# A change to a kernel

A Trainium2 kernel in raw Bass. Each change is traced through the code before it is run; then its result is given, and at the end why.

## The inputs

From the reference program:

~~~python
kernel_name = 'mk_macaron_d4_jaxref_r8_d9d932'
~~~

The reference program's inputs, by name, type and shape:

~~~text
L0_attn_x: float32 [4, 512, 128]
L0_attn_qkv_w: float32 [384, 128]
L0_attn_qkv_b: float32 [384]
L0_attn_proj_w: float32 [128, 128]
L0_attn_proj_b: float32 [128]
L0_attn_rel_pos_emb: float32 [255, 128]
L0_ffn_gate_w: float32 [8, 128]
L0_ffn_w1: float32 [8, 128, 512]
L0_ffn_b1: float32 [8, 512]
L0_ffn_w2: float32 [8, 512, 128]
L0_ffn_b2: float32 [8, 128]
L1_attn_Wq1: float32 [64, 128]
L1_attn_Wk1: float32 [64, 128]
L1_attn_Wq2: float32 [128, 128]
L1_attn_Wk2: float32 [128, 128]
L1_attn_Wv: float32 [128, 128]
L1_attn_Wo: float32 [128, 128]
L1_attn_bo: float32 [128]
L1_ffn_gate_weight: float32 [8, 128]
L1_ffn_w_gate: float32 [8, 64, 128]
L1_ffn_w_up: float32 [8, 64, 128]
L1_ffn_w_down: float32 [8, 128, 64]
L1_ffn_ws_gate: float32 [128, 128]
L1_ffn_ws_up: float32 [128, 128]
L1_ffn_ws_down: float32 [128, 128]
L2_attn_W_in: float32 [128, 256]
L2_attn_b_in: float32 [256]
L2_attn_W_out: float32 [128, 128]
L2_attn_b_out: float32 [128]
L2_ffn_w_gate: float32 [8, 128]
L2_ffn_w_in: float32 [8, 512, 128]
L2_ffn_w_out: float32 [8, 128, 512]
L3_attn_ln_gamma: float32 [128]
L3_attn_ln_beta: float32 [128]
L3_attn_W_qkv: float32 [384, 128]
L3_attn_b_qkv: float32 [384]
L3_attn_W_out: float32 [128, 128]
L3_attn_b_out: float32 [128]
L3_ffn_wg: float32 [128, 8]
L3_ffn_w1: float32 [8, 128, 512]
L3_ffn_b1: float32 [8, 512]
L3_ffn_w2: float32 [8, 512, 128]
L3_ffn_b2: float32 [8, 128]
~~~

## The kernel

This version passes the check below. Parts that the changes do not touch are left out, as marked.

~~~python
from contextlib import ExitStack
import concourse.bass as bass
from concourse import mybir
from concourse.bass import IndirectOffsetOnAxis
F32 = mybir.dt.float32
BF16 = mybir.dt.bfloat16
F16 = mybir.dt.float16
U32 = mybir.dt.uint32
ALU = mybir.AluOpType
ACT = mybir.ActivationFunctionType
AX = mybir.AxisListType.X
P = 128
B, T, D = 4, 512, 128
TOKENS = B * T
TILES = TOKENS // P
GROUP = T // P
E = 8
HID = 512
CH = HID // P
HEADS, HD = 16, 8
EPS = 1e-5
CAP0 = -(-5 * TOKENS // (4 * E))
CAP3 = 2 * -(-TOKENS // E)
# ... lines 24 to 29 stand in the diff
        return g.spent[-1][1]
    return sem
def clear_semaphores(g, kept=()):
    g.nc.clear_and_free_semaphores([s for name, s in g.spent if name not in kept])
    g.nc.all_engine_barrier(sem_only=True)
    g.spent[:] = [(name, s) for name, s in g.spent if name in kept]
def keep_clock(g, pe, bank, times):
    for _ in range(times):
        g.nc.tensor.matmul(bank[:], g.identb[:], g.identb[:, None, :].to_broadcast([P, GROUP, P]), start=True, stop=True)
class LayerNormSems:
    def __init__(self, sem, twice=False, gate=None):
        self.stats, self.moments, self.var_eps = sem("ln_stats"), sem("ln_moments"), sem("ln_var_eps")
        self.rstd, self.xn = sem("ln_rstd"), sem("ln_rows")
        self.xnt_psum, self.xnt = sem("ln_rows_transposed"), sem("ln_columns")
        self.twice = twice
        self.gate = gate
        if gate is not None:
            self.logits_psum, self.logits = sem("ln_logits_psum"), sem("ln_logits")
# ... lines 48 to 79 stand in the diff
        self.var, self.rstd = sb("ln_var_pair", [P, 2, TILES]), sb("ln_rstd_pair", [P, 2, TILES])
        self.factor, self.shift = sb("ln_factor", [P, TILES]), sb("ln_shift", [P, TILES])
    def stats(self, v, b):
        g, nc, s, cols = self.g, self.g.nc, self.s, slice(GROUP * b, GROUP * (b + 1))
        ln_tile_stats(g, v, s, b)
        v.wait_ge(s.stats, GROUP * (b + 1))
        for i in range(GROUP * b, GROUP * (b + 1)):
            nc.vector.bn_aggr(g.moments[:, i, :], g.stats[:, i, :]).then_inc(s.moments, 1)
        v.wait_ge(s.moments, GROUP * (b + 1))
        nc.vector.tensor_scalar(self.var[:, 0, cols], g.moments[:, cols, 1], EPS, None, ALU.add).then_inc(s.var_eps, 1)
        nc.vector.tensor_scalar(self.var[:, 1, cols], g.moments[:, cols, 1], 1.0 + EPS, EPS * EPS, ALU.mult, ALU.add
                                ).then_inc(s.inner_var, 1)
    def roots(self, pool, b):
        g, s, cols = self.g, self.s, slice(GROUP * b, GROUP * (b + 1))
        pool.wait_ge(s.var_eps, b + 1)
        pool.wait_ge(s.inner_var, b + 1)
        g.nc.gpsimd.tensor_tensor(self.rstd[:, :, cols], self.var[:, :, cols],
                                  g.neg_half[:, None, cols].to_broadcast([P, 2, GROUP]), ALU.pow).then_inc(s.rstd, 1)
    def rows(self, v, b):
        g, nc, s, cols = self.g, self.g.nc, self.s, slice(GROUP * b, GROUP * (b + 1))
        v.wait_ge(s.rstd, b + 1)
        for i in range(GROUP * b, GROUP * (b + 1)):
            nc.vector.tensor_scalar(g.xn[:, i, 0:D], g.x[:, i, :], g.moments[:, i, 0:1], self.rstd[:, 1, i:i + 1],
                                    ALU.subtract, ALU.mult).then_inc(s.xn, 1)
        nc.vector.tensor_scalar(self.factor[:, cols], self.rstd[:, 0, cols], 1.0, None, ALU.add).then_inc(s.affine, 1)
        nc.vector.scalar_tensor_tensor(self.shift[:, cols], g.moments[:, cols, 0], -1.0, self.rstd[:, 0, cols],
                                       ALU.mult, ALU.mult).then_inc(s.affine, 1)
    def residual(self, act, b):
        g, s = self.g, self.s
        act.wait_ge(s.xn, GROUP * (b + 1))
        act.wait_ge(s.affine, 2 * (b + 1))
        for i in range(GROUP * b, GROUP * (b + 1)):
# ... lines 112 to 121 stand in the diff
    act.wait_ge(s.xnt_psum, b + 1)
    dst = g.xnt[:, b * T:(b + 1) * T]
    if s.twice:
        g.nc.scalar.activation(dst, bank[:], ACT.Identity, bias=g.gamma_beta[:, 1:2], scale=g.gamma_beta[:, 0:1]
                               ).then_inc(s.xnt, 1)
    else:
        g.nc.scalar.copy(dst, bank[:]).then_inc(s.xnt, 1)
def ln_logits(g, pe, s, b, bank):
    if s.gate is None:
        return
    pe.wait_ge(s.xnt, b + 1)
    for j in range(GROUP):
        i = GROUP * b + j
        mm = g.nc.tensor.matmul(bank[:, j * E:(j + 1) * E], g.xnt[:, i * P:(i + 1) * P], s.gate, start=True, stop=True)
    mm.then_inc(s.logits_psum, 1)
def ln_copy_logits(g, act, s, b, bank):
    if s.gate is None:
        return
    act.wait_ge(s.logits_psum, b + 1)
    g.nc.scalar.copy(g.logits[:, GROUP * b:GROUP * (b + 1), :],
                     bank[:, 0:GROUP * E].rearrange("p (t e) -> p t e", e=E)).then_inc(s.logits, 1)
def ln_columns_and_logits(g, act, s, groups, banks):
    for b in groups:
        ln_columns(g, act, s, b, banks(b))
        if b - 1 in groups:
            ln_copy_logits(g, act, s, b - 1, banks(b - 1))
    ln_copy_logits(g, act, s, groups[-1], banks(groups[-1]))
def ln_transpose_and_logits(g, pe, s, groups, banks):
    for b in groups:
        ln_transpose(g, pe, s, b, banks(b))
# ... lines 152 to 159 left out
def zero_returned(g, queue, half):
    rows = g.returned[half * TOKENS:(half + 1) * TOKENS, :]
    queue.dma_start(rows.rearrange("(p j) d -> p j d", p=P),
                    g.untaken[:, None, 0:D].to_broadcast([P, TILES, D])).then_inc(g.returned_zeroed, 16)
class Lead:
    def __init__(self, g, beside, routing):
# ... lines 166 to 170 left out
        self.ln = LayerNormSems(sem, gate=g.gates[:, 0, :])
        self.rank_bank = g.bank[4:8]
        self.steps = 0
    def sync(self, sp):
# ... lines 175 to 180 left out
        sp.dma_start(g.gamma_beta[:], g.a["l3_gamma_beta"]).then_inc(self.small_loaded, 16)
# ... lines 182 to 185 left out
        g, ln = self.g, self.ln
# ... lines 187 to 204 left out
    def scalar(self, act):
        g = self.g
        act.wait_ge(self.masked, 6)
        g.nc.scalar.copy(g.xn[:, :, D], g.token[:, 0:TILES]).then_inc(self.numbered, 1)
# ... lines 209 to 211 left out
    def vector(self, v):
        g, nc, ln, routing = self.g, self.g.nc, self.ln, self.routing
        nc.vector.memset(g.neg_half[:], -0.5)
# ... lines 215 to 227 left out
        for b in range(B + 1):
            if b < B:
                v.wait_ge(ln.logits, b + 1)
# ... lines 231 to 238 left out
    def gpsimd(self, pool, near):
        g, nc, beside = self.g, self.g.nc, self.beside
        after = lambda ins: self.after(pool, ins)
        nc.gpsimd.memset(g.ident[:], 0.0).then_inc(self.ident_made, 1)
        pool.wait_ge(self.ident_made, 1)
        nc.gpsimd.affine_select(out=g.ident[:], in_=g.ident[:], compare_op=ALU.not_equal, fill=1.0,
                                base=0, pattern=[[-1, P]], channel_multiplier=1).then_inc(self.ident_made, 1)
        pool.wait_ge(self.ident_made, 2)
        after(nc.gpsimd.tensor_copy(g.identb[:], g.ident[:]))
        after(nc.gpsimd.tensor_copy(beside.identh[:], g.ident[:]))
        after(nc.gpsimd.memset(g.onesb[:], 1.0))
        after(nc.gpsimd.affine_select(out=g.uptob[:], in_=g.onesb[:], compare_op=ALU.is_ge, fill=0.0,
                                      base=0, pattern=[[1, P]], channel_multiplier=-1))
# ... lines 252 to 257 left out
        for b in range(B):
            self.routing.scatter(pool, 0, b, g.xn, near if b == B - 1 else None)
# ... lines 260 to 266 left out
        after(nc.gpsimd.affine_select(out=g.mask_kq[:], in_=g.mask_kq[:], compare_op=ALU.is_ge, fill=MASKED,
                                      base=0, pattern=[[1, P]], channel_multiplier=-1))
        after(nc.gpsimd.memset(g.mask_qk[:], 0.0))
        after(nc.gpsimd.affine_select(out=g.mask_qk[:], in_=g.mask_qk[:], compare_op=ALU.is_ge, fill=MASKED,
                                      base=0, pattern=[[-1, P]], channel_multiplier=1))
        pool.wait_ge(self.routing.scattered, 16 * TILES)
        for half in range(2):
            for part, unit in enumerate((RelativeBias.UNIT, 1.0)):
                rows = slice(HALF * half + STRIP * part, HALF * half + STRIP * (part + 1))
                after(nc.gpsimd.affine_select(out=beside.flips[rows, :], in_=beside.flips[rows, :], compare_op=ALU.not_equal,
                                              fill=unit, base=1 - STRIP, pattern=[[1, STRIP]], channel_multiplier=1))
            after(nc.gpsimd.memset(beside.qk[HALF * half + STRIP:HALF * (half + 1), :, :], 0.0))
# ... lines 279 to 281 left out
def first_max_step(g, step, scores, best, work, onehot, tie):
# ... lines 283 to 288 left out
    if step == 2:
        return v.tensor_tensor(work, work, g.rev[:, 0:tiles, :], ALU.mult)
# ... lines 291 to 293 left out
class Routing:
# ... lines 295 to 322 left out
    def choose_step(self, v, step, c, b):
        g = self.g
        group = slice(GROUP * b, GROUP * (b + 1))
# ... lines 326 to 367 left out
    def copy_second(self, act, b):
        tiles = slice(GROUP * b, GROUP * (b + 1))
        self.g.nc.scalar.copy(self.g.second_rows[:, tiles, 0:D], self.g.xn[:, tiles, 0:D]).then_inc(self.second_rows_ready, 1)
# ... lines 371 to 392 left out
    def place_second_step(self, v, step, b, bank):
# ... lines 394 to 398 left out
        elif step == 1:
            v.wait_ge(self.chosen[1], b + 1)
            v.wait_ge(self.counted[1], b + 1)
            ops.tensor_tensor(self.pair[:], bank[:, 0:2 * GROUP * E].rearrange("p (h t e) -> p h t e", h=2, e=E),
                              self.hot[:, 1:2, here, :].to_broadcast([P, 2, GROUP, E]), ALU.mult).then_inc(self.taken[1], 1)
# ... lines 404 to 418 left out
    def place_step(self, v, step, b, bank):
# ... lines 420 to 422 left out
        if step == 0:
            v.wait_ge(self.chosen[0], b + 1)
            v.wait_ge(self.counted[0], b + 1)
            ops.tensor_tensor(self.product[:, 0:GROUP, :], bank[:, 0:GROUP * E].rearrange("p (k e) -> p k e", e=E),
                              self.hot[:, 0, mine, :], ALU.mult).then_inc(self.taken[0], 1)
# ... lines 428 to 430 left out
        else:
            ops.scalar_tensor_tensor(self.scatter_i[:, mine], self.rank[:, mine], float(E), self.tie[:, 0, mine],
                                     ALU.mult, ALU.subtract).then_inc(self.slots_ready[0], 1)
# ... lines 434 to 453 left out
def moe_capacity(g, name, routing, routed, w1, b1, w2, b2, last=False, twice=False, gate=None, beside=None, prefetch=None,
# ... lines 455 to 462 left out
    with ExitStack() as ctx:
        sem = semaphores(g, name)
        sb = lambda n, shape, dt=F32: ctx.enter_context(nc.sbuf_tensor(f"{name}_{n}", shape, dt))
        ln = None if last else LayerNormSems(sem, twice, gate)
# ... lines 467 to 489 left out
        logits = g.logits
# ... lines 491 to 516 left out
        through = E - 1 if gather else E
# ... lines 518 to 672 left out
        def _(act):
# ... lines 674 to 682 left out
            def copy_columns(e, i):
                act.wait_ge(dt_psum, e + 1)
                nc.scalar.copy(dt_sb[i][:], xnt_bank[i][:, 0:cap]).then_inc(dt_ready, 1)
            def hidden(e, i):
                for c in range(CH):
                    act.wait_ge(h_psum, CH * e + c + 1)
                    nc.scalar.activation(h_sb[i][:, c, :], h_bank[c][:, 0:cap], ACT.Relu,
                                         bias=b1_sb[:, bass.ds(e * CH + c, 1)]).then_inc(h_ready, 1)
# ... lines 691 to 719 left out
        def _(v):
# ... lines 721 to 739 left out
            if choices == 1:
                nc.vector.tensor_tensor(expd[:], logits[:], best[:, 0, :, None].to_broadcast([P, TILES, E]),
                                        ALU.subtract).then_inc(exp_in, 1)
# ... lines 743 to 745 left out
            else:
                nc.vector.tensor_tensor(expd[:, :, 0], best[:, 1, :], best[:, 0, :], ALU.subtract).then_inc(exp_in, 1)
# ... lines 748 to 816 left out
            def add_rows(b):
                v.wait_ge(returned[b], 16 * choices)
                for c in range(choices):
# ... lines 820 to 827 left out
                    for j in range(GROUP * b, GROUP * (b + 1)):
                        k = c * TILES + j
                        nc.vector.scalar_tensor_tensor(g.x[:, j, :], back[:, k, :], weight[:, k:k + 1],
                                                       g.x[:, j, :], ALU.mult, ALU.add).then_inc(added, 1)
            def add_gathered(b):
# ... lines 833 to 835 left out
                for j in range(GROUP):
                    k = GROUP * b + j
                    nc.vector.scalar_tensor_tensor(g.x[:, k, :], g.bank[2 + b][:, j * D:(j + 1) * D], last_weight[:, 0, k:k + 1],
                                                   g.x[:, k, :], ALU.mult, ALU.add).then_inc(last_added, 1)
            stats = lambda b: twofold.stats(v, b) if twice else ln_stats(g, v, ln, b)
# ... lines 841 to 913 left out
def ffn1(g, name, weights, gate=None, prefetch=None, fill=()):
    nc, a = g.nc, g.a
    routed, chunks = 4, FFN_CHUNKS
    with ExitStack() as ctx:
        sem = semaphores(g, name)
        sb = lambda n, shape, dt=F32: ctx.enter_context(nc.sbuf_tensor(f"{name}_{n}", shape, dt))
        ln = LayerNormSems(sem, gate=gate)
# ... lines 921 to 924 left out
        xnt = g.xnt
# ... lines 926 to 1000 left out
        def _(act):
            nc.scalar.activation(scores[:], g.logits[:], ACT.Sigmoid).then_inc(scores_done, 1)
            def copy_combine(half):
                act.wait_ge(turned, half + 1)
# ... lines 1005 to 1023 left out
        def _(v):
# ... lines 1025 to 1045 left out
            nc.vector.tensor_tensor(part(2), combine[:], part(1), ALU.subtract).then_inc(weights_ready, 1)
            def add(b):
                v.wait_ge(y_psum, b + 1)
                rows = g.x[:, GROUP * b:GROUP * (b + 1), :].rearrange("p t d -> p (t d)")
                nc.vector.scalar_tensor_tensor(rows, y_bank[:], 0.5, rows, ALU.mult, ALU.add).then_inc(summed, 1)
                v.wait_ge(summed, b + 1)
            m = 0
            for k, (b, c) in enumerate(units):
                v.wait_ge(silu_done, k + 1)
                v.wait_ge(u_psum, k + 1)
                dst = hid[:, b % 2, c, :]
                if c == 0 and b >= 2:
                    v.wait_ge(y_psum, b - 1)
                if c < routed:
                    if k >= 2:
                        v.wait_ge(hidden, k - 1)
                    nc.vector.tensor_tensor(prod[:, k % 2, :], silu[:, k % 2, :], u_bank[k % 2][:],
                                            ALU.mult).then_inc(gated, 1)
# ... lines 1064 to 1066 left out
                    nc.vector.tensor_tensor(dst, prod[:, k % 2, :], cb_bank[:], ALU.mult).then_inc(hidden, 1)
                else:
                    nc.vector.tensor_tensor(dst, silu[:, k % 2, :], u_bank[k % 2][:], ALU.mult).then_inc(hidden, 1)
# ... lines 1070 to 1083 left out
class ExpertProducts:
# ... lines 1085 to 1092 left out
    def load(self, sp, e):
        a, i, pair = self.g.a, e // 2, slice(2 * CH * (e % 2), 2 * CH * (e % 2 + 1))
        rows = slice(2 * e * HID, 2 * (e + 1) * HID)
        for dst, src in ((self.w_in, a["l2_w_in"]), (self.w_out, a["l2_w_out"])):
            sp.dma_start(dst[:, i, pair, :], src[rows, :].rearrange("(c p) d -> p c d", p=P)).then_inc(self.loaded[i], 16)
# ... lines 1098 to 1105 left out
    def copy(self, act, banks):
        for i in range(2):
            act.wait_ge(self.product, i + 1)
            self.g.nc.scalar.copy(self.products[:, i, :], banks[i][:]).then_inc(self.copied, 1)
def ffn2(g, name, products, gate=None, prefetch=None, routing=None):
    nc, a = g.nc, g.a
    with ExitStack() as ctx:
        sem = semaphores(g, name)
        sb = lambda n, shape, dt=F32: ctx.enter_context(nc.sbuf_tensor(f"{name}_{n}", shape, dt))
        ln = LayerNormSems(sem, gate=gate)
# ... lines 1116 to 1118 left out
        xnt, logits = g.xnt, g.logits
# ... lines 1120 to 1130 left out
        def read(b, u):
            tile, half = u
# ... lines 1133 to 1144 left out
        def _(pe):
# ... lines 1146 to 1152 left out
            for k, (b, u) in enumerate(units):
                i, half = GROUP * b + u[0], u[1]
# ... lines 1155 to 1175 left out
        def _(act):
# ... lines 1177 to 1180 left out
            def scale(b, tile):
                act.wait_ge(y_psum, len(order) * b + order.index((tile, 1)) + 1)
                for e in range(GROUP):
                    nc.scalar.activation(shares[:, b % 2, e, tile, :], bank_of(b, (tile, 1))[:, e * D:(e + 1) * D], ACT.Identity,
                                         scale=weight[:, GROUP * b + tile, GROUP + e:GROUP + e + 1]).then_inc(scaled, 1)
# ... lines 1186 to 1205 left out
        def _(v):
# ... lines 1207 to 1214 left out
            nc.vector.tensor_tensor(delta[:], best[:, 1, :], best[:, 0, :], ALU.subtract).then_inc(exp_in, 1)
# ... lines 1216 to 1248 left out
            def route_first(b):
                v.wait_ge(ln.logits, b + 1)
# ... lines 1251 to 1278 left out
class RecurrenceWeights:
# ... lines 1280 to 1284 left out
    def load(self, sp):
        a = self.g.a
        for dst, src in ((self.win, a["l2_win"]), (self.wout, a["l2_wout"]), (self.bin, a["l2_bin"]),
                         (self.bout, a["l2_bout"].partition_broadcast(P))):
            sp.dma_start(dst[:], src).then_inc(self.loaded, 16)
def recurrence2(g, name, weights, gate):
    nc, a = g.nc, g.a
    with ExitStack() as ctx:
        sem = semaphores(g, name)
        sb = lambda n, shape, dt=F32: ctx.enter_context(nc.sbuf_tensor(f"{name}_{n}", shape, dt))
        ln = LayerNormSems(sem, gate=gate)
# ... lines 1296 to 1298 left out
        xnt = g.xnt
# ... lines 1300 to 1306 left out
        def _(pe):
# ... lines 1308 to 1330 left out
            for b in (B - 2, B - 1):
                ln_logits(g, pe, ln, b - 1, xnt_bank[(b + 1) % 2])
                pe.wait_ge(ln.logits, b - 1)
# ... lines 1334 to 1336 left out
        def _(act):
            for b in range(B):
# ... lines 1339 to 1343 left out
                nc.scalar.activation(sh[:, b % 2, :], hid_bank[b % 2][:], ACT.Sigmoid, bias=bin_sb[:, 1:2]).then_inc(sig, 1)
# ... lines 1345 to 1353 left out
        def _(v):
# ... lines 1355 to 1369 left out
            for b in range(B):
                v.wait_ge(sig, b + 1)
                after(nc.vector.scalar_tensor_tensor(silu[:, b % 2, :], hid_bank[b % 2][:], bin_sb[:, 1:2],
                                                     sh[:, b % 2, :], ALU.add, ALU.mult))
                nc.vector.scalar_tensor_tensor(drive[:, b % 2, :], silu[:, b % 2, :], 0.1, sg[:, b % 2, :],
                                               ALU.mult, ALU.mult).then_inc(used, 1)
# ... lines 1376 to 1378 left out
                nc.vector.tensor_tensor_scan(states[:, b % 2, :], decay[:], drive[:, b % 2, :], 0.0,
                                             ALU.mult, ALU.add).then_inc(scanned, 1)
# ... lines 1381 to 1392 left out
GH = HEADS // GROUPS
# ... lines 1394 to 1398 left out
BIAS_PARTS = 2
# ... lines 1400 to 1406 left out
KR = R1 * R2
# ... lines 1408 to 1412 left out
class RelativeBias:
# ... lines 1414 to 1432 left out
    def load(self, sp):
        a = self.g.a
        for k, src in enumerate((a["l0_rel"], a["l0_rel_back"], a["l0_rel"][P - 1, :].partition_broadcast(P))):
            sp.dma_start(self.tables[:, k, :], src).then_inc(self.loaded, 16)
# ... lines 1437 to 1442 left out
    def sum_heads(self, v):
# ... lines 1444 to 1449 left out
        nc.vector.tensor_tensor(self.sums[:, 0:2, :], self.sums[:, 0:2, :],
                                self.sums[:, 2:3, :].to_broadcast([P, 2, HEADS]), ALU.subtract).then_inc(self.less_last, 1)
        v.wait_ge(self.less_last, 1)
        nc.vector.tensor_scalar(parts[:, self.HI:self.BACK + 1:self.BACK - self.HI, :], self.sums[:, 0:2, :],
                                1.0 / self.UNIT, None, ALU.mult).then_inc(self.split, 1)
        v.wait_ge(self.split, 1)
        nc.vector.scalar_tensor_tensor(self.rest[:], parts[:, self.HI, :], -self.UNIT, self.sums[:, 0, :],
                                       ALU.mult, ALU.add).then_inc(self.split, 1)
# ... lines 1458 to 1463 left out
    def copy_lines(self, act, bank):
        act.wait_ge(self.lines_filled, 3)
        act.wait_ge(self.turned, 1)
        self.g.nc.scalar.copy(self.line[:, P:2 * P], bank.bitcast(F16)[0:self.ROWS, 0:P]).then_inc(self.lined, 1)
# ... lines 1468 to 1470 left out
    def load_tiles(self, sp, step):
        half, part = divmod(step, BIAS_PARTS)
        at = HALF * half + STRIP * part
# ... lines 1474 to 1477 left out
        sp.dma_start(self.kq[at:at + STRIP, :, :], bass.AP(lines, (part * HEADS + half) * self.L + 1, window)
                     ).then_inc(self.tiled, 16)
        if part == 0:
            sp.dma_start(self.qk[at:at + STRIP, :, :], bass.AP(lines, (self.BACK * HEADS + half) * self.L, window)
                         ).then_inc(self.tiled, 16)
class AttentionWeights:
# ... lines 1484 to 1495 left out
    def load(self, sp):
# ... lines 1497 to 1502 left out
        for dst, src in pairs + [(self.wo, part("wo")), (self.bo, part("bo").partition_broadcast(P))]:
            sp.dma_start(dst[:], src).then_inc(self.loaded, 16)
class AttentionStart:
    def __init__(self, g, ctx, name, weights):
        sem = semaphores(g, name)
        sb = lambda n, shape, dt=F32: ctx.enter_context(g.nc.sbuf_tensor(f"{name}_{n}", shape, dt))
        self.g, self.weights, self.scale = g, weights, HD ** -0.5
# ... lines 1510 to 1521 left out
    def scale_bias(self, v):
        v.wait_ge(self.weights.loaded, self.weights.loads)
        self.g.nc.vector.tensor_scalar(self.bq_scaled[:], self.weights.bq[:], self.scale, None, ALU.mult
                                       ).then_inc(self.q_scaled, 1)
    def place_ones(self, pool, i):
        for r in range(2):
            self.g.nc.gpsimd.memset(self.k_op[HALF * r + 32:HALF * (r + 1), i, :, :], -1.0).then_inc(self.ones_placed, 1)
            pool.wait_ge(self.ones_placed, 2 * i + r + 1)
    def zero_values(self, pool, i):
        nc, by_half = self.g.nc, self.values[:].rearrange("p b (c t) h w -> p (b c) (t h) w", c=2)[:, i]
        nc.gpsimd.memset(by_half, 0.0).then_inc(self.values_zeroed, 1)
        pool.wait_ge(self.values_zeroed, 2 * i + 1)
        nc.gpsimd.memset(by_half[:, :, HD:HD + 1], 1.0).then_inc(self.values_zeroed, 1)
        pool.wait_ge(self.values_zeroed, 2 * i + 2)
    def place(self, pool, step):
        if step < RING:
            self.place_ones(pool, step)
        else:
            self.zero_values(pool, step - RING)
    def project(self, pe, ln, banks):
        pe.wait_ge(self.weights.loaded, self.weights.loads)
        pe.wait_ge(ln.xnt, 1)
        for w, bank in zip((self.weights.wq, self.weights.wk), banks):
            self.g.nc.tensor.matmul(bank[:], w[:], self.g.xnt[:, 0:T], start=True, stop=True).then_inc(self.proj, 1)
    def take(self, act, banks):
        nc = self.g.nc
        act.wait_ge(self.q_scaled, 1)
        for side, bias, scale in ((0, self.bq_scaled, self.scale), (1, self.weights.bk, 1.0)):
            act.wait_ge(self.proj, side + 1)
            nc.scalar.activation(self.rest[:, side, :], banks[side][:], ACT.Identity, bias=bias[:, 0:1], scale=scale
                                 ).then_inc(self.taken, 1)
            act.wait_ge(self.taken, side + 1)
            nc.scalar.copy(self.parts[:, side, 0, :], self.rest[:, side, :]).then_inc(self.hi_ready, 1)
    def middle(self, act):
        for side in range(2):
            act.wait_ge(self.rem_ready, side + 1)
            self.g.nc.scalar.copy(self.parts[:, side, 1, :], self.rest[:, side, :]).then_inc(self.mid_ready, 1)
    def remainders(self, pool):
        for side in range(2):
            pool.wait_ge(self.hi_ready, side + 1)
            self.g.nc.gpsimd.tensor_tensor(self.rest[:, side, :], self.rest[:, side, :], self.parts[:, side, 0, :],
                                           ALU.subtract).then_inc(self.rem_ready, 1)
    def low(self, pool):
        for side in range(2):
            pool.wait_ge(self.mid_ready, side + 1)
            self.g.nc.gpsimd.tensor_tensor(self.parts[:, side, 2, :], self.rest[:, side, :], self.parts[:, side, 1, :],
                                           ALU.subtract).then_inc(self.parts_ready, 1)
    def write_side(self, queue, b, side, rows, done):
        dst = self.g.terms[b % 2][side]
        times = ((0, 0, 3), (3, 1, 2), (5, 2, 1)) if side == 0 else ((0, 0, 3), (3, 0, 2), (5, 0, 1))
        for at, part, n in times:
            if side == 0:
                src = self.parts[rows, 0, part:part + 1, :].to_broadcast([rows.stop - rows.start, n, T])
            else:
                src = self.parts[rows, 1, 0:n, :]
            queue.dma_start(dst[at:at + n, rows, :].rearrange("j r t -> r j t"), src).then_inc(done, 16)
# ... lines 1578 to 1584 left out
    def first_operands(self, sp):
        for side in range(2):
            sp.wait_ge(self.parts_ready, side + 1)
            self.write_side(sp, 0, side, slice(0, GROUP_ROWS), self.first_written)
# ... lines 1589 to 1591 left out
    def other_rows(self, sp):
        for side in range(2):
            self.write_side(sp, 0, side, slice(GROUP_ROWS, P), self.other_written)
# ... lines 1595 to 1599 left out
def attention(g, name, kind, weights, gate, bias=None, routing=None, begun=None, queries=None, later=None):
# ... lines 1601 to 1603 left out
    scale = HD ** -0.5 if split else KR ** -0.5
# ... lines 1605 to 1619 left out
    with ExitStack() as ctx:
        sem = semaphores(g, name)
        sb = lambda n, shape, dt=F32: ctx.enter_context(nc.sbuf_tensor(f"{name}_{n}", shape, dt))
        if kind == 0:
            bias_kq, bias_qk, flips = bias
        ln = LayerNormSems(sem, gate=gate)
# ... lines 1626 to 1644 left out
        columns_of = lambda b: g.xnt[:, b * T:(b + 1) * T]
# ... lines 1646 to 1675 left out
        def make_outer(engine, ops, G, side):
# ... lines 1677 to 1680 left out
            for t in range(GROUP):
# ... lines 1682 to 1686 left out
                ins = ops.tensor_tensor(outer[:, G % 2, side, t, :].rearrange("p (r s j) -> p r s j", r=R1, s=R2),
                                        one[:, :, None, :].to_broadcast(wide),
                                        two[:, None, :, :].to_broadcast(wide), ALU.mult)
# ... lines 1690 to 1746 left out
        def _(pe):
            misc_last, other_last = [], []
            def bank_free(last, *reader):
                for s, value in last:
                    pe.wait_ge(s, value)
                last[:] = [reader]
            def crossed_scores(rows, cols, p, u):
                strips = [slice(at, at + STRIP) for at in range(0, P, STRIP)] if kind == 0 else [slice(0, P)]
                own = lambda G: (G % RING, G * X + p * U + u, PAIRS * (G % GROUPS) + p)
                for h in range(2):
                    near, far = slice(HALF * h, HALF * (h + 1)), slice(HALF * (1 - h), HALF * (2 - h))
                    if rows is not None:
# ... lines 1759 to 1761 left out
                    if cols is not None:
                        ci, ck, cpair = own(cols)
                        if ck >= 1:
                            pe.wait_ge(probs_ready, 2 * (ck - 1) + h + 1)
                        if h == 0 and p * U + u == 0:
                            pe.wait_ge(max_loaded[cols % 2], 16 * max_loads * (cols // 2 + 1))
                    c0 = 0
                    for t, s in zip(row_units[u], units[u]):
                        w = width[s]
                        for strip in strips:
                            one = slice(strip.start, strip.stop)
                            if cols is not None:
                                own_rows = slice(near.start, near.start + K_ROWS)
                                key = slice(s * P + one.start, s * P + one.stop)
# ... lines 1776 to 1778 left out
                            if rows is not None:
                                own_rows = slice(far.start, far.start + MAX_AT)
                                query = slice(t * P + one.start, t * P + one.stop)
# ... lines 1782 to 1786 left out
                    for t, s in zip(row_units[u], units[u]) if kind == 0 else ():
                        w = width[s]
                        by = min(2 * P, w)
                        for c in range(STRIPS):
                            one = slice(P - STRIP * (c + 1), P - STRIP * c)
                            if cols is not None:
# ... lines 1793 to 1795 left out
                            if rows is not None:
# ... lines 1797 to 1800 left out
                    if cols is not None:
                        col.then_inc(cols_psum, 1)
                    if rows is not None and h == 1:
                        row.then_inc(rows_psum, 1)
            def rows_unit(G, p, u):
# ... lines 1806 to 1808 left out
                for t in row_units[u]:
                    query, w = slice(t * P, (t + 1) * P), keys_seen[t]
# ... lines 1811 to 1824 left out
            def columns_unit(G, p, u, r):
# ... lines 1826 to 1828 left out
                for s in units[u]:
                    dst = g.psum[:, cols_bank + r, c0:c0 + width[s]]
                    key, query = slice(s * P, (s + 1) * P), slice(first_query[s], T)
                    nc.tensor.matmul(dst, k_op[0:3 * KR, i, 0, j, key], q_op[0:3 * KR, i, 0, j, query],
                                     start=c0 == 0, stop=False, skip_group_check=True)
                    mm = nc.tensor.matmul(dst, k_op[0:K_ROWS1, i, 1, j, key], q_op[0:K_ROWS1, i, 1, j, query],
# ... lines 1835 to 1837 left out
            def context_half(G, x):
                s, half = divmod(x, 2)
                if half == 0:
# ... lines 1841 to 1845 left out
                for j in range(GH):
                    mm = nc.tensor.matmul(o_bank[VW * j:VW * (j + 1), 2 * P * half:2 * P * (half + 1)],
                                          values[:, G // GROUPS % 2, s, GH * (G % GROUPS) + j, :],
                                          probs[:, G % 2, j, offset[s] + 2 * P * half:offset[s] + 2 * P * (half + 1)],
# ... lines 1850 to 1868 left out
            def turn_context(G):
                pe.wait_ge(o_copied, G + 1)
                bank_free(misc_last, t_norm, G + 1)
                for t in range(GROUP):
                    mm = nc.tensor.transpose(misc_bank[:, t * P:(t + 1) * P], context_t[:, t * P:(t + 1) * P], g.ident[:])
                mm.then_inc(t_psum, 1)
            def turn_rows(b):
                pe.wait_ge(t_norm, GROUPS * (b + 1))
                bank_free(misc_last, c_ready, b + 1)
                for t in range(GROUP):
                    mm = nc.tensor.transpose(misc_bank[:, t * P:(t + 1) * P], context[:, t, :], g.ident[:])
                mm.then_inc(c_psum, 1)
            def project_out(b):
                pe.wait_ge(c_ready, b + 1)
                bank_free(misc_last, added, b + 1)
                for t in range(GROUP):
                    mm = nc.tensor.matmul(misc_bank[:, t * D:(t + 1) * D], columns[:, t * P:(t + 1) * P], wo[:],
                                          start=True, stop=True)
                mm.then_inc(y_psum, 1)
            def turn_norm(b):
                bank_free(misc_last, ln.xnt, b + 1)
                ln_transpose(g, pe, ln, b, misc_bank)
            def norm_logits(b):
                if gate is not None:
                    bank_free(misc_last, ln.logits, b + 1)
                    ln_logits(g, pe, ln, b, misc_bank)
            def project_qk(b, side):
                bank_free(misc_last, taken, 2 * b + side + 1)
                nc.tensor.matmul(misc_bank[:], (wq, wk)[side][:], columns_of(b), start=True, stop=True).then_inc(proj, 1)
            def project_values(b):
                bank_free(misc_last, v_ready, b + 1)
                for t in range(GROUP):
                    mm = nc.tensor.matmul(misc_bank[:, t * D:(t + 1) * D], columns_of(b)[:, t * P:(t + 1) * P], wv[:],
                                          start=True, stop=True)
                mm.then_inc(v_psum, 1)
            def first_tiles():
                pe.wait_ge(loaded, weights.loads)
                for t in range(GROUP):
                    nc.tensor.matmul(g.bank[t][:], columns_of(0)[:, t * P:(t + 1) * P], wqk[:], start=True, stop=True
                                     ).then_inc(proj, 1)
            def project_tile(b, t):
                bank_free(misc_last, taken, GROUP * b + t + 1)
                nc.tensor.matmul(misc_bank[:], columns_of(b)[:, t * P:(t + 1) * P], wqk[:], start=True, stop=True
                                 ).then_inc(proj, 1)
            def turn_outer(G, side, bank, last):
                pe.wait_ge(outer_ready[side], G + 1)
                bank_free(last, outer_taken, 2 * G + side + 1)
                for t in range(GROUP):
                    mm = nc.tensor.transpose(bank[:, t * P:(t + 1) * P], outer[:, G % 2, side, t, :], g.ident[:])
                mm.then_inc(outer_psum, 1)
            def split_turn(n, b, q, turn):
                done = 0 <= b - 1 < B
                if turn == 0:
                    if q == 0 and 0 <= b - 2 < B - 1:
                        norm_logits(b - 2)
                    if q == 1 and routing and 0 <= b - 2 < B - 1:
                        bank_free(misc_last, routing.taken[0], b - 1)
# ... lines 1926 to 1941 left out
                elif turn == 5:
                    if q == 2 and routing.choices == 2 and 0 <= b - 2 < B - 1:
                        bank_free(misc_last, routing.taken[1], b - 1)
# ... lines 1945 to 1947 left out
            def outer_turn(n, b, q, turn):
                done, early = 0 <= b - 1 < B, n + 5 < GROUPS
                if turn == 0:
                    if 0 <= n + 5 < NG:
                        turn_outer(n + 5, 0, misc_bank, misc_last)
# ... lines 1953 to 1964 left out
                elif turn == 4:
                    if 0 <= n + 5 < NG and not early:
                        turn_outer(n + 5, 1, misc_bank, misc_last)
# ... lines 1968 to 1976 left out
            for n, b, q in slots():
# ... lines 1978 to 1982 left out
                for x in range(X):
# ... lines 1984 to 1999 left out
                    if x in context_at and 0 <= n - 1 < NG:
                        if n == 1 and x == 1 and not split:
                            bank_free(other_last, o_copied, 1)
                        (context_step if causal else context_half)(n - 1, context_at[x])
        @block.scalar
        def _(act):
# ... lines 2006 to 2014 left out
            def copy_context(G):
# ... lines 2016 to 2018 left out
                nc.scalar.copy(context_t[:], o_bank[:]).then_inc(o_copied, 1)
            def copy_columns(b):
# ... lines 2021 to 2023 left out
                nc.scalar.copy(columns[:], misc_bank[:]).then_inc(c_ready, 1)
            def take_qk(b, side):
# ... lines 2026 to 2028 left out
                nc.scalar.activation(rest[:, side, :], misc_bank[:], ACT.Identity, bias=(bq_scaled, bk)[side][:, 0:1],
                                     scale=(scale, 1.0)[side]).then_inc(taken, 1)
            def take_tile(b, t):
# ... lines 2032 to 2037 left out
                nc.scalar.mul(pj[:, b % 2, t, 0:HEADS * R1], bank[:, 0:HEADS * R1], scale)
                nc.scalar.copy(pj[:, b % 2, t, HEADS * R1:T], bank[:, HEADS * R1:T]).then_inc(taken, 1)
            def take_outer(G, side, bank):
# ... lines 2041 to 2043 left out
                nc.scalar.copy(rest[:, G % 2, side, :], bank[:]).then_inc(outer_taken, 1)
            def middle_outer(G, side):
                act.wait_ge(rem_ready, 2 * G + side + 1)
                nc.scalar.copy(parts[:, G % 2, side, 1, :], rest[:, G % 2, side, :]).then_inc(mid_ready, 1)
# ... lines 2048 to 2109 left out
        def _(v):
# ... lines 2111 to 2125 left out
            def split_maxima(G):
# ... lines 2127 to 2137 left out
                nc.vector.tensor_tensor(part(1), best, part(0), ALU.subtract).then_inc(max_step, 1)
# ... lines 2139 to 2142 left out
            def normalise(G):
# ... lines 2144 to 2149 left out
                dst = context[:, :, GH * q * HD:GH * (q + 1) * HD].rearrange("p t (j d) -> p t j d", d=HD)
                nc.vector.tensor_tensor(dst, by_head[:, :, :, 0:HD], recip[:, :, :, None].to_broadcast([P, GROUP, GH, HD]),
                                        ALU.mult).then_inc(t_norm, 1)
# ... lines 2153 to 2169 left out
            def outer_rest(G, side):
                v.wait_ge(hi_ready, 2 * G + side + 1)
                nc.vector.tensor_tensor(rest[:, G % 2, side, :], rest[:, G % 2, side, :], parts[:, G % 2, side, 2 * side, :],
                                        ALU.subtract).then_inc(rem_ready, 1)
            def route_next(r, q, turn):
                if q == 0:
                    if turn == 1:
                        v.wait_ge(ln.logits, r + 1)
# ... lines 2178 to 2252 left out
        def _(pool):
# ... lines 2254 to 2258 left out
            def low_outer(G, side):
                pool.wait_ge(mid_ready, 2 * G + side + 1)
                nc.gpsimd.tensor_tensor(parts[:, G % 2, side, 2 - 2 * side, :], rest[:, G % 2, side, :],
                                        parts[:, G % 2, side, 1, :], ALU.subtract).then_inc(parts_ready, 1)
# ... lines 2263 to 2348 left out
class Shared:
    def __init__(self, nc, a, out):
# ... lines 2351 to 2356 left out
        self.xn = sb("normalised_rows", [P, TILES, D + 1])
        self.xnt = sb("normalised_columns", [P, TOKENS])
        self.gates = sb("gates", [P, 4, E])
        self.logits = sb("logits", [P, TILES, E])
        self.gamma_beta = sb("gamma_beta", [P, 2])
# ... lines 2362 to 2365 left out
        self.stats = sb("stats", [P, TILES, 6])
        self.moments = sb("moments", [P, TILES, 2])
        self.var_eps = sb("var_eps", [P, TILES])
        self.rstd = sb("rstd", [P, TILES])
        self.neg_half = sb("neg_half", [P, TILES])
        self.ident = sb("ident", [P, P])
# ... lines 2372 to 2379 left out
        self.psum = nc.alloc_psum_tensor("psum", [P, 8, T], F32)
        self.bank = [self.psum[:, i, :] for i in range(8)]
        self.terms = [[nc.dram_tensor(f"score_terms{i}_{side}", (TERMS, P, T), BF16).ap() for side in range(2)]
# ... lines 2383 to 2389 left out
def program(nc, a, out, wanted=range(12)):
    g = Shared(nc, a, out)
    gate = [g.gates[:, layer, :] for layer in range(4)]
# ... lines 2393 to 2395 left out
    with ExitStack() as held:
# ... lines 2397 to 2400 left out
        with ExitStack() as routes:
            first, second = route(routes, 0, "route0_0", 1, CAP0), route(routes, 1, "route0_1", 1, CAP0)
            with ExitStack() as ctx:
                weights = AttentionWeights(g, ctx, 0)
                bias_kq = ctx.enter_context(nc.sbuf_tensor("bias_kq", [P, HEADS // 2, STRIP_WIDTH], F16))
                bias_qk = ctx.enter_context(nc.sbuf_tensor("bias_qk", [P, HEADS // 2, STRIP_WIDTH], F16))
                flips = ctx.enter_context(nc.sbuf_tensor("flips", [P, STRIP], F16))
                begun = AttentionStart(g, ctx, "att0", weights)
                with ExitStack() as beside:
                    bias = RelativeBias(g, beside, "bias", bias_kq, bias_qk, flips)
# ... lines 2411 to 2454 left out
    for layer, w, bias, wo, bo in (("l0", "L0_attn_qkv_w", "L0_attn_qkv_b", "L0_attn_proj_w", "L0_attn_proj_b"),
                                   ("l3", "L3_attn_W_qkv", "L3_attn_b_qkv", "L3_attn_W_out", "L3_attn_b_out")):
# ... lines 2457 to 2489 left out
~~~

## The check

Each version is built for the chip and then run in the instruction-level simulator with its race detector on. The run must end, and the outputs must be finite and agree with the reference within bounds. A version can fail by a data race, a semaphore race, a deadlock, NaN or inf, wrong values, a read of memory that it has not written, or a refusal by the build. The simulator fills memory that was never written with NaN and refuses most reads of bytes that still belong to an earlier tile.

## Change 1, to the kernel above

~~~diff
--- before.py
+++ after.py
@@ -24,6 +24,7 @@
 OUT_OF_BOUNDS = 1.0e6
 MASKED = -1.0e30
 F16_LEAST = -65504.0
+PAIR = GROUP // 2
 def semaphores(g, name):
     def sem(n):
         g.spent.append((name, g.nc.alloc_semaphore(f"{name}_{n}")))
@@ -48,32 +49,40 @@
         if twice:
             self.inner_var, self.affine = sem("ln_inner_var"), sem("ln_affine")
 def ln_stats(g, v, s, b, src=None):
-    ln_tile_stats(g, v, s, b, src)
-    ln_moments(g, v, s, b)
+    src = g.x if src is None else src
+    for h in range(2):
+        for i in range(GROUP * b + PAIR * h, GROUP * b + PAIR * (h + 1)):
+            g.nc.vector.bn_stats(g.stats[:, i, :], src[:, i, 0:D]).then_inc(s.stats, 1)
+        ln_pair_moments(g, v, s, b, h)
+        ln_pair_var(g, v, s, b, h)
+def ln_pair_var(g, v, s, b, h):
+    cols = slice(GROUP * b + PAIR * h, GROUP * b + PAIR * (h + 1))
+    v.wait_ge(s.moments, cols.stop)
+    g.nc.vector.tensor_scalar(g.var_eps[:, cols], g.moments[:, cols, 1], EPS, None, ALU.add).then_inc(s.var_eps, 1)
+def ln_pair_moments(g, v, s, b, h):
+    for i in range(GROUP * b + PAIR * h, GROUP * b + PAIR * (h + 1)):
+        v.wait_ge(s.stats, i + 1)
+        g.nc.vector.bn_aggr(g.moments[:, i, :], g.stats[:, i, :]).then_inc(s.moments, 1)
 def ln_tile_stats(g, v, s, b, src=None):
     src = g.x if src is None else src
     for i in range(GROUP * b, GROUP * (b + 1)):
         g.nc.vector.bn_stats(g.stats[:, i, :], src[:, i, 0:D]).then_inc(s.stats, 1)
 def ln_moments(g, v, s, b):
-    nc = g.nc
-    v.wait_ge(s.stats, GROUP * (b + 1))
-    for i in range(GROUP * b, GROUP * (b + 1)):
-        nc.vector.bn_aggr(g.moments[:, i, :], g.stats[:, i, :]).then_inc(s.moments, 1)
-    v.wait_ge(s.moments, GROUP * (b + 1))
-    nc.vector.tensor_scalar(g.var_eps[:, GROUP * b:GROUP * (b + 1)],
-                            g.moments[:, GROUP * b:GROUP * (b + 1), 1],
-                            EPS, None, ALU.add).then_inc(s.var_eps, 1)
+    for h in range(2):
+        ln_pair_moments(g, v, s, b, h)
+        ln_pair_var(g, v, s, b, h)
 def ln_rstd(g, pool, s, b):
-    cols = slice(GROUP * b, GROUP * (b + 1))
-    pool.wait_ge(s.var_eps, b + 1)
-    g.nc.gpsimd.tensor_tensor(g.rstd[:, cols], g.var_eps[:, cols], g.neg_half[:, cols],
-                              ALU.pow).then_inc(s.rstd, 1)
+    for h in range(2):
+        cols = slice(GROUP * b + PAIR * h, GROUP * b + PAIR * (h + 1))
+        pool.wait_ge(s.var_eps, 2 * b + h + 1)
+        g.nc.gpsimd.tensor_tensor(g.rstd[:, cols], g.var_eps[:, cols], g.neg_half[:, cols], ALU.pow).then_inc(s.rstd, 1)
 def ln_rows(g, v, s, b, src=None):
     src = g.x if src is None else src
-    v.wait_ge(s.rstd, b + 1)
-    for i in range(GROUP * b, GROUP * (b + 1)):
-        g.nc.vector.tensor_scalar(g.xn[:, i, 0:D], src[:, i, 0:D], g.moments[:, i, 0:1],
-                                  g.rstd[:, i:i + 1], ALU.subtract, ALU.mult).then_inc(s.xn, 1)
+    for h in range(2):
+        v.wait_ge(s.rstd, 2 * b + h + 1)
+        for i in range(GROUP * b + PAIR * h, GROUP * b + PAIR * (h + 1)):
+            g.nc.vector.tensor_scalar(g.xn[:, i, 0:D], src[:, i, 0:D], g.moments[:, i, 0:1],
+                                      g.rstd[:, i:i + 1], ALU.subtract, ALU.mult).then_inc(s.xn, 1)
 class TwofoldNorm:
     def __init__(self, g, sb, s):
         self.g, self.s = g, s
@@ -112,10 +121,11 @@
             g.nc.scalar.activation(g.x[:, i, :], g.x[:, i, :], ACT.Identity, bias=self.shift[:, i:i + 1],
                                    scale=self.factor[:, i:i + 1])
 def ln_transpose(g, pe, s, b, bank, one_bank=False):
-    pe.wait_ge(s.xn, GROUP * (b + 1))
     if one_bank and b >= 1:
         pe.wait_ge(s.xnt if s.gate is None else s.logits, b)
     for j in range(GROUP):
+        if j % PAIR == 0:
+            pe.wait_ge(s.xn, GROUP * b + j + PAIR)
         mm = g.nc.tensor.transpose(bank[:, j * P:(j + 1) * P], g.xn[:, GROUP * b + j, 0:D], g.ident[:])
     mm.then_inc(s.xnt_psum, 1)
 def ln_columns(g, act, s, b, bank):
~~~

### Trace

1. The diff, hunk by hunk.
 - Constants: adds `PAIR = GROUP // 2`, which is 4 // 2 = 2 with `GROUP = T // P` = 512 / 128.
 - `ln_stats`: works in two pairs; touches `g.stats`, `g.moments`, `g.var_eps`, and semaphores `stats`, `moments`, `var_eps`.
 - New `ln_pair_var` and `ln_pair_moments`; `ln_moments` now calls them twice.
 - `ln_rstd`: two `pow` instructions per group, with `var_eps` waits and `rstd` increments per pair.
 - `ln_rows`: an `rstd` wait per pair; `xn` still rises by one per tile.
 - `ln_transpose`: the single `xn` wait becomes one at j = 0 and one at j = 2, after the `one_bank` wait.

2. Vector counts in `ln_stats`. For b = 0, h = 0, tiles 0 and 1 raise `stats` to 2. `v.wait_ge(s.stats, i + 1)` asks 1 and then 2, and each `bn_aggr` follows its own wait. `v.wait_ge(s.moments, cols.stop)` asks 2 before `tensor_scalar` reads `moments[:, 0:2, 1]`. For h = 1 the values are stats 3 and 4, moments 4. For b = 2 the moments waits are 10 and 12; for b = 3, 14 and 16, the final totals. All increments come from one engine, whose queue is strict FIFO by the Trainium skill's PSUM page, and every value is the full count of the tiles needed. The same-engine read-after-write, which the skill's VectorE page says the DRAIN does not make safe, has its semaphore at both places: bn_stats to bn_aggr, and bn_aggr to tensor_scalar.

3. `ln_moments` after `ln_tile_stats`. All four bn_stats are issued first, and the waits i + 1 count tiles cumulatively. For b = 1 they are 5, 6, then moments 6, then 7, 8, then moments 8. These values do not depend on whether statistics were interleaved by pair or issued by group. This closes.

4. `var_eps` to the pool. Each group raises it twice, so the pair with index 2b + h is published at 2b + h + 1. The pool's `pool.wait_ge(s.var_eps, 2 * b + h + 1)` asks 1, 2 for b = 0; 5, 6 for b = 2; 7, 8 for b = 3. The producer reaches 8. The columns on both sides are `GROUP * b + PAIR * h` to `GROUP * b + PAIR * (h + 1)`. `neg_half` has TILES = 16 columns and was already read by this function over the same columns. Operands are [P, 2] in SBUF, so the pool engine touches no PSUM. The two `pow` instructions use disjoint columns and neither reads the other's output, so the lack of a barrier between Q7 cores does not matter.

5. `rstd` to the rows. The pool raises it to 2b + h + 1 after that pair; `ln_rows` asks the same numbers. An `rstd` value of 1 covers columns 0:2, and the vector rows read `rstd[:, 0:1]` and `rstd[:, 1:2]`. For b = 3, h = 1 the wait is 8 and tiles 14, 15 are read. `moments` was awaited on the vector engine before `var_eps`, so its read is also covered.

6. Do counts differ in the twofold variant? `TwofoldNorm.stats` increments `var_eps` once per group itself; `roots` waits `b + 1` and increments `rstd` once; `rows` waits `b + 1`. It calls only `ln_tile_stats`, which keeps its body, so it never mixes with the paired helpers. Its `stats` and `moments` waits remain 4(b + 1). In `moe_capacity` the line `twofold.stats(v, b) if twice else ln_stats(g, v, ln, b)` picks one family. Whether the pool and row calls are picked the same way lies in omitted lines. These were already distinct functions over distinct `rstd` buffers, which the change leaves in place.

7. `ln_transpose`. j = 0 waits 4b + 2 before reading tiles 4b, 4b + 1; j = 2 waits 4b + 4 before tiles 4b + 2, 4b + 3. For b = 0 these are 2 and 4, for b = 2 they are 10 and 12, for b = 3 they are 14 and 16. Both `ln_rows` and `TwofoldNorm.rows` raise `xn` once per tile in order, so the counts fit both. `xnt_psum` still rises on the last transpose. The Trainium skill's tensor page says matmuls complete in program order, so the reader of the bank sees all four.

8. Did the old wait on 4(b + 1) protect more than the rows? It ordered the first transposes after everything on the vector engine up to the fourth row. Could the bank still be read by a vector add, such as `g.bank[2 + b][:, j * D:(j + 1) * D]` in `add_gathered`, when the earlier wait passes? The old `ln_stats` issued bn_stats on all four tiles with no wait inside, so data for the whole group had to be awaited before the call. The new first bn_stats has the same position. `xn` 4b + 2 implies pair 0's `rstd`, hence its `var_eps`, hence bn_stats of tile 4b, hence the vector waits before the call. What lies between 4b + 2 and 4b + 4 in the paired code is only SBUF work on pair 1. In `ffn1` this is visible: `v.wait_ge(summed, b + 1)` ends `add(b)`. In the attention phase `turn_norm` calls `bank_free` first, so that bank has its own wait. The call sites in `moe_capacity` are omitted; the argument rests on the old body.

9. With `one_bank`, the wait on `xnt` or `logits` at b precedes the first transpose; only its order relative to the `xn` wait changes. Both must hold before j = 0 writes, so the bank cannot be overwritten early.

10. Can the halves deadlock? The vector engine issues both pairs of statistics without waiting for the pool, so `var_eps` reaches 2b + 2 independently. The pool then raises `rstd` twice without waiting for rows. The PE's pause after two transposes waits for vector rows that need only `rstd`. No printed edge runs from the first two transposes back to pair 1's rows.

11. Names and other uses. `PAIR` is a new module constant; printed code has `PAIRS`, lower-case `pair` locals and `self.pair`, none of which rebinds it. Module lines 1394 to 1412 are partly omitted. No printed line outside the helpers and `TwofoldNorm` waits on `var_eps` or `rstd`. In `Lead` the norm calls are omitted, so an inline copy there using old counts cannot be excluded from the print.

12. Weighing. The helpers form a closed chain: 2 `var_eps`, 2 `rstd` and 4 `xn` per group on both ends. The riskiest new access is the first pair's transposes into a bank after only `xn` 4b + 2. It is closed by `ln_stats` reading every tile without inner waits in the earlier form, which forces the group-wide wait in front of it. The remaining doubt is an omitted direct use of the recounted semaphores. The forecast is a pass.

Verdict before the run: it passes the check (chance of passing: 87 in 100).

### Result

The version passed the check. It also gave the right result on a Trainium2 chip.

## Why change 1 passed

A near version failed with a data race:

~~~text
PsumBankConflict: PSUM bank conflict (core 0): Activation READ(psum) and the earlier PE WRITE(psum) both use PSUM bank 0, partitions 0-31, and nothing orders them: the earlier instruction is PE instruction #4 and engine Activation is only synchronized with PE instructions through #2.
Prior Instruction I-170 :  PE Matmult out=[dt.float32@psum_set+384:[[4096, 128], [1, 128]]] in=[dt.float32@ident_set:[[128, 128], [1, 128]], dt.float32@normalised_rows_set+387:[[2064, 128], [1, 128]]] start_tensor_calc=True stop_tensor_calc=True is_transpose=True tile_size=(128, 128) tile_position=(0, 0)  update:S[setup_ln_rows_transposed]++1
[cut]
~~~

From that version to this one (the hunks that bear on the fault; 2 others are left out):

~~~diff
--- before.py
+++ after.py
@@ -123,30 +123,24 @@
 def ln_transpose(g, pe, s, b, bank, one_bank=False):
     if one_bank and b >= 1:
-        if s.gate is None:
-            pe.wait_ge(s.xnt, 2 * b)
-        else:
-            pe.wait_ge(s.logits, b)
-    for h in range(2):
-        pe.wait_ge(s.xn, GROUP * b + PAIR * (h + 1))
-        for j in range(PAIR * h, PAIR * (h + 1)):
-            mm = g.nc.tensor.transpose(bank[:, j * P:(j + 1) * P], g.xn[:, GROUP * b + j, 0:D], g.ident[:])
-        mm.then_inc(s.xnt_psum, 1)
+        pe.wait_ge(s.xnt if s.gate is None else s.logits, b)
+    for j in range(GROUP):
+        if j % PAIR == 0:
+            pe.wait_ge(s.xn, GROUP * b + j + PAIR)
+        mm = g.nc.tensor.transpose(bank[:, j * P:(j + 1) * P], g.xn[:, GROUP * b + j, 0:D], g.ident[:])
+    mm.then_inc(s.xnt_psum, 1)
 def ln_columns(g, act, s, b, bank):
-    for h in range(2):
-        half = slice(PAIR * P * h, PAIR * P * (h + 1))
-        dst = g.xnt[:, b * T + half.start:b * T + half.stop]
-        act.wait_ge(s.xnt_psum, 2 * b + h + 1)
-        if s.twice:
-            g.nc.scalar.activation(dst, bank[:, half], ACT.Identity, bias=g.gamma_beta[:, 1:2], scale=g.gamma_beta[:, 0:1]
-                                   ).then_inc(s.xnt, 1)
-        else:
-            g.nc.scalar.copy(dst, bank[:, half]).then_inc(s.xnt, 1)
+    act.wait_ge(s.xnt_psum, b + 1)
+    dst = g.xnt[:, b * T:(b + 1) * T]
+    if s.twice:
+        g.nc.scalar.activation(dst, bank[:], ACT.Identity, bias=g.gamma_beta[:, 1:2], scale=g.gamma_beta[:, 0:1]
+                               ).then_inc(s.xnt, 1)
+    else:
+        g.nc.scalar.copy(dst, bank[:]).then_inc(s.xnt, 1)
 def ln_logits(g, pe, s, b, bank):
     if s.gate is None:
         return
+    pe.wait_ge(s.xnt, b + 1)
     for j in range(GROUP):
         i = GROUP * b + j
-        if j % PAIR == 0:
-            pe.wait_ge(s.xnt, 2 * b + j // PAIR + 1)
         mm = g.nc.tensor.matmul(bank[:, j * E:(j + 1) * E], g.xnt[:, i * P:(i + 1) * P], s.gate, start=True, stop=True)
     mm.then_inc(s.logits_psum, 1)
~~~

The easiest place to break is the four transposes of one group, which all write one PSUM bank. The change now lets the first two start at `xn` = 2 (b = 0), but the reader still waits for all four: `mm.then_inc(s.xnt_psum, 1)` stands after the `for j` loop, on the last transpose, and `ln_columns` does `act.wait_ge(s.xnt_psum, b + 1)` before it reads `bank[:]`.

The near version put an increment after each pair and let ScalarE copy a half at `2 * b + h + 1`. The message fits its first group: the prior Matmult is a transpose to `psum_set+384` from `normalised_rows_set+387`, which is 3 × 128 and 3 × 129, so j = 3. It is PE instruction #4, while Activation is synchronized only through #2, the second transpose. The bank and partitions 0-31 are the same. The part of the message shown does not print the reading instruction; it is likely the copy of the first half, whose columns are disjoint from that write.

The deciding rule is that two engines must not touch one bank and quadrant unordered. It comes from the message and from the Trainium skill's PSUM page, which says disjoint columns of one bank still collide. The paired `var_eps` and `rstd` counts also agree, ending at 8 on both sides.

The trace in hindsight. Step 7 decided it: `xnt_psum` rises only on the last transpose, so the reader sees all four. Step 12 ranked an older reader of the bank as the riskiest place, whereas the near version failed on the reader that follows; step 7 had already closed that one. Recounted: `moments` waits 10, 12, 14, 16; `var_eps` and `rstd` waits up to 8; `xn` waits 2 and 4, up to 14 and 16. Steps 6, 8 and 11 leaned on left-out call sites; step 8 inferred them from the old body. The pass settles, for the runs made, that no left-out line clashes with the new counts.

To carry over. When a group's waits are split into pairs while its transposes share one PSUM bank, check that the reader's semaphore still rises only after the last write to that bank; disjoint columns do not separate two engines.
